# A change to a kernel

A Trainium2 kernel in Tile. Each change is traced through the code before it is run; then its result is given, and at the end why.

## The inputs

From the reference program:

~~~python
kernel_name = 'mk_perceiver_d2_seqx_r4_71cb23'
~~~

The reference program's inputs, by name, type and shape:

~~~text
x: float32 [2, 256, 256]
ctx_512: float32 [2, 4096, 128]
L0_xattn_Wq: float32 [256, 256]
L0_xattn_Wkv: float32 [512, 128]
L0_xattn_Wo: float32 [256, 256]
L0_attn_conv_w: float32 [256, 1, 4]
L0_attn_conv_b: float32 [256]
L0_attn_A: float32 [256, 16]
L0_attn_Bp_w: float32 [16, 256]
L0_attn_Bp_b: float32 [16]
L0_attn_Cp_w: float32 [16, 256]
L0_attn_Cp_b: float32 [16]
L0_attn_D: float32 [256]
L0_attn_gate_w: float32 [256, 256]
L0_attn_gate_b: float32 [256]
L0_attn_out_w: float32 [256, 256]
L0_attn_out_b: float32 [256]
L0_attn_ln_g: float32 [256]
L0_attn_ln_b: float32 [256]
L0_ffn_w_freq_real: float32 [256, 256]
L0_ffn_w_freq_imag: float32 [256, 256]
L0_ffn_bias: float32 [256]
L1_xattn_Wq: float32 [256, 256]
L1_xattn_bq: float32 [256]
L1_xattn_Wk: float32 [128, 256]
L1_xattn_bk: float32 [256]
L1_xattn_Wv: float32 [128, 256]
L1_xattn_bv: float32 [256]
L1_attn_wq: float32 [256, 256]
L1_attn_bq: float32 [256]
L1_attn_wk: float32 [256, 256]
L1_attn_bk: float32 [256]
L1_attn_wv: float32 [256, 256]
L1_attn_bv: float32 [256]
L1_attn_wo: float32 [256, 256]
L1_attn_bo: float32 [256]
L1_ffn_W1: float32 [8, 1024, 256]
L1_ffn_W2: float32 [8, 256, 1024]
L1_ffn_Wr: float32 [8, 256]
~~~

## The kernel

This version passes the check below. Parts that the changes do not touch are left out, as marked.

~~~python
import math
from contextlib import ExitStack
from itertools import chain
import concourse.bass as bass
import concourse.tile as tile
from concourse import mybir
from concourse.masks import make_identity
F32 = mybir.dt.float32
AF = mybir.ActivationFunctionType
ALU = mybir.AluOpType
AX = mybir.AxisListType
P = 128
B, NQ, D = 2, 256, 256
NT = B * NQ // P
NC, CD = 4096, 128
H, DH = 16, 16
NG = 4
VW = DH + 1
NS = 16
E, FF = 8, 1024
NF = FF // P
TOP_Q = min(NQ, max(1, int(math.log(NQ))))
TOP_E = 2
EPS = 1e-5
BOUND = 1e30
LOWEST = -3.0e38
ORDER = "".join(
# ... lines 28 to 40 left out
def perceiver(tc: tile.TileContext, d: dict, out: bass.AP):
    with ExitStack() as ctx:
        again = layers(ctx, tc, d, out, general=False)
    with tc.If(again > 0):
        with ExitStack() as ctx:
            layers(ctx, tc, d, out, general=True)
def layers(ctx: ExitStack, tc: tile.TileContext, d: dict, out: bass.AP, general: bool):
    nc = tc.nc
    pool = lambda name, bufs: tc.tile_pool(name=name, bufs=bufs)
    const = ctx.enter_context(pool("const", 1))
    acts = ctx.enter_context(pool("acts", 1))
    small = ctx.enter_context(pool("small", 4))
    big = ctx.enter_context(pool("big", 1))
    first_banks = ExitStack()
    psum = lambda name, bufs: first_banks.enter_context(
        tc.tile_pool(name=name, bufs=bufs, space=bass.MemoryType.PSUM)
    )
    ps2, ps1, psa = psum("ps2", 3), psum("ps1", 1), psum("psa", 1)
    def bank(name):
        return ps1.tile([P, 512], F32, tag="bank", name=name)
    def large(tag, name):
        return big.tile([P, 4096], F32, tag=tag, name=name)
    def banks(name):
        return ps2.tile([P, 2, 512], F32, tag="banks", name=name)
    ident = const.tile([P, P], F32, tag="ident", name="ident")
    make_identity(nc, ident)
    negm = const.tile([P, 2, 4, 32], F32, tag="negm", name="negm")
    nc.gpsimd.memset(negm, 0.0)
    def load(name, shape, src, eng=None):
        t = const.tile(shape, F32, tag=name, name=name)
        (eng or nc.sync).dma_start(out=t, in_=src)
        return t
    def load_w(name, eng=None):
        src = d[name]
        k, n = src.shape
        return load(name, [P, k // P, n], src.rearrange("(c p) n -> p c n", p=P), eng)
# ... lines 77 to 79 left out
    one0 = const.tile([P, 1], F32, tag="one0", name="one0")
# ... lines 81 to 84 left out
    def load_ctxT(b, c, eng):
        s = slice(c * NC // 4, (c + 1) * NC // 4)
        eng.dma_start(out=ctxT[b][:, s], in_=d["ctxT"][b, :, s])
# ... lines 88 to 92 left out
    cols = const.tile([P, 2, d["cols"].shape[1]], F32, tag="cols", name="cols")
    wo0, bcw, gate_w, out_w, x1_wq, x1_wkT, x1_wv, a1_wq, a1_wk, a1_wv, a1_wo, wr = (
        const.tile([P, d[n].shape[0] // P, d[n].shape[1]], F32, tag=n, name=n)
# ... lines 96 to 100 left out
    bcb = const.tile([P, 2 * NS], F32, tag="l0_bcb", name="l0_bcb")
    nrow = d["rows"].shape[0]
    rows = const.tile([P, nrow, D], F32, tag="rows", name="rows")
    a1_qb = const.tile([P, NG], F32, tag="a1_qb", name="a1_qb")
    a1_kb = const.tile([P, NG], F32, tag="a1_kb", name="a1_kb")
    def late(t, *src):
        def load(behind):
            nc.gpsimd.tensor_copy(t[:, 0, :1] if len(t.shape) == 3 else t[:, :1], behind)
            for o, i in src:
                nc.gpsimd.dma_start(out=o, in_=i)
        return load
    def ctxT1(c):
        o = ctxT[1][:, c * NC // 4 : (c + 1) * NC // 4]
        return late(o, (o, d["ctxT"][1, :, c * NC // 4 : (c + 1) * NC // 4]))
    LATE = [ctxT1(c) for c in range(4)] + [
# ... lines 116 to 133 left out
        def __init__(self, engine):
            self.engine = engine
        def __getattr__(self, name):
            def call(*args, **kw):
                i = getattr(self.engine, name)(*args, **kw)
                return tc.keep_in_program_order(i) if in_order[0] else i
            return call
    te, ve, se = Engine(nc.tensor), Engine(nc.vector), Engine(nc.scalar)
    def rstd_of(mv):
        n = mv.shape[1]
        r = small.tile([P, n], F32, tag="rstd", name="rstd")
        ve.tensor_scalar_add(r, mv[:, :, 1], EPS)
        ve.reciprocal(r, r)
        yield
        se.activation(r, r, AF.Sqrt)
        yield
        return r
    def rstd_by_vector(mv):
        n = mv.shape[1]
        v = small.tile([P, n], F32, tag="rstd", name="var")
        r = small.tile([P, n], F32, tag="rstd", name="rstd")
        t = small.tile([P, n], F32, tag="rstd", name="rt")
        ve.tensor_scalar_add(v, mv[:, :, 1], EPS)
        i32 = mybir.dt.int32
        ve.tensor_scalar(r.bitcast(i32), v.bitcast(i32), -0.5, float(0x5F3759DF), ALU.mult, ALU.add)
        yield
        for _ in range(4):
            ve.scalar_tensor_tensor(t, r, -0.5, r, ALU.mult, ALU.mult)
            ve.tensor_mul(t, t, v)
            ve.scalar_tensor_tensor(r, t, 1.5, r, ALU.add, ALU.mult)
            yield
        return r
    def normalised(src, dst, rstd_of=rstd_of):
        n = src.shape[1]
        st = small.tile([P, n, 6], F32, tag="bnst", name="bnst")
        mv = small.tile([P, n, 2], F32, tag="bnmv", name="bnmv")
# ... lines 170 to 174 left out
        for t in range(n):
            ve.tensor_scalar(
                dst[:, t, :], src[:, t, :], mv[:, t, 0:1], r[:, t : t + 1], ALU.subtract, ALU.mult
            )
            yield
    def turned(src, dst, ps):
        for c in range(2):
            for t in range(2):
                te.transpose(
                    ps[:, c * NQ + t * P : c * NQ + (t + 1) * P], src[:, t, c * P : (c + 1) * P], ident
                )
        yield
        se.copy(dst.rearrange("p c n -> p (c n)"), ps)
        yield
    XN = lambda b: acts.tile([P, 2, D], F32, tag=f"xn{b}", name=f"xn{b}")
    XNT = lambda b: acts.tile([P, 2, NQ], F32, tag=f"xnT{b}", name=f"xnT{b}")
    def of(b):
        return x[:, 2 * b : 2 * b + 2, :]
    def project(ps, w, cs, src):
        for c in range(2):
            te.matmul(ps, lhsT=w[:, c, cs], rhs=src[:, c, :], start=(c == 0), stop=(c == 1))
    def project_rows(ps, src, t, w):
        for c in range(2):
            te.matmul(
                ps, lhsT=src[:, c, t * P : (t + 1) * P], rhs=w[:, c, :], start=(c == 0), stop=(c == 1)
            )
    def lowest_of(m, negm):
        for qt in range(2):
            ve.tensor_scalar_mul(negm[:, qt, :, 0], m(qt), -1.0)
    def lower(q, negm, ps):
        for qt in range(2):
            te.transpose(
                ps[:, qt * P : (qt + 1) * P], negm[:, qt, :, :].rearrange("p j r -> p (j r)"), ident
            )
        yield
        ve.tensor_tensor(q, q, ps[:, :NQ], ALU.add)
        yield
    def add_rows(b, src, w, bank):
        srcT = XNT(b)
        yield from turned(src, srcT, bank("ps_tr"))
        ps = bank("ps_wo")
        for t in range(2):
            project_rows(ps[:, t * D : (t + 1) * D], srcT, t, w)
            yield
        ve.tensor_tensor(of(b), of(b), ps.rearrange("p (t e) -> p t e", t=2), ALU.add)
        yield
    NB = 2 * E - 1
    ALWAYS = E + 4
    DIRECT = 3
    STORED = ALWAYS - 2
    route = ctx.enter_context(pool("route", 1))
    above = route.tile([P, P], F32, tag="above", name="above")
    ones = route.tile([P, P], F32, tag="ones", name="ones")
    first_slot = route.tile([P, E], F32, tag="first_slot", name="first_slot")
    rank = route.tile([P, E], F32, tag="rank", name="rank")
    further = route.tile([P, E - 1], F32, tag="further", name="further")
    dram = ctx.enter_context(tc.tile_pool(name="dram", bufs=1, space=bass.MemoryType.DRAM))
    x_slots = dram.tile([NB * P, D], F32, tag="x_slots", name="x_slots")
    y_slots = dram.tile([STORED * P, D], F32, tag="y_slots", name="y_slots")
# ... lines 234 to 246 left out
    spectral = const.tile([P, 2, D], F32, tag="l0_wk", name="spectral")
    decay = const.tile([P, 2, NS], F32, tag="decay", name="decay")
    sp, U, STATE = {}, {}, {}
    def spectral_loads():
        m = large("K0", "sp").rearrange("p (i c n) -> p i c n", i=8, c=2)
        for i, name in enumerate(("wr", "wi", "cos", "sin", "ncos", "reT", "nimT")):
            sp[name] = m[:, i, :, :]
            if i < 4:
                nc.sync.dma_start(out=sp[name], in_=d["l0_" + name].rearrange("(c p) n -> p c n", p=P))
    def spectral_matrix(bank):
        def product(terms, dst, scale):
            ps = bank("ps_f")
            for i in range(2):
                for n, (l, r) in enumerate(terms):
                    for c in range(2):
                        te.matmul(
                            ps[:, i * D : (i + 1) * D], lhsT=l[:, c, i * P : (i + 1) * P], rhs=r[:, c, :],
                            start=(n == 0 and c == 0), stop=(n == len(terms) - 1 and c == 1),
                        )
                    yield
            se.mul(dst.rearrange("p i n -> p (i n)"), ps, scale)
            yield
# ... lines 269 to 275 left out
    qk_b = const.tile([P, 4], F32, tag="qk_b", name="qk_b")
    def context_maps(bank):
        ps = bank("ps_wqT")
# ... lines 279 to 286 left out
        ps = bank("ps_maps")
# ... lines 288 to 307 left out
    def state_prologue(b, bank):
        yield from add_rows(b, O[b], wo0, bank)
        xn = XN(b)
        yield from normalised(of(b), xn, rstd_of if b else rstd_by_vector)
        xnT = XNT(b)
        yield from turned(xn, xnT, bank("ps_tr"))
        yield
        main = large("P", "states") if b else big.tile([P, 4368], F32, tag="V0", name="states")
# ... lines 316 to 338 left out
        for c in range(2):
            for k in range(1, 4):
                ve.scalar_tensor_tensor(
                    u[:, c, k:], xnT[:, c, : NQ - k], cols[:, c, CONV_W + 3 - k : CONV_W + 4 - k], u[:, c, k:],
                    ALU.mult, ALU.add,
                )
                yield
        if b == 0:
            minus = small.tile([P, 2, 2], F32, tag="minus", name="minus")
# ... lines 348 to 352 left out
            ):
# ... lines 354 to 360 left out
                for c in range(2):
                    ve.scalar_tensor_tensor(o[:, c, :], z[:, c, :], cols[:, c, col : col + 1], e[:, c, :], ALU.add, ALU.mult)
                yield
        else:
# ... lines 365 to 372 left out
        ps = bank("ps_ut")
# ... lines 374 to 389 left out
    def state_loop(b, bank, by_vector):
# ... lines 391 to 393 left out
        IN = {}
        def weighted(n):
            for t in range(2):
                se.mul(a["ub"][n % 2][:, t, :], ut[:, t, :], bcT[:, t, n : n + 1])
        def into(n):
            IN[n] = bank("ps_in")
            for t in range(2):
                for c in range(2):
                    te.transpose(
                        IN[n][:, c * NQ + t * P : c * NQ + (t + 1) * P],
                        a["ub"][n % 2][:, t, c * P : (c + 1) * P], ident,
                    )
        def scan(n):
            for c in range(2):
                ve.tensor_tensor_scan(
                    a["h"][n % 3][:, c, :], decay[:, c, n : n + 1].to_broadcast([P, NQ]),
                    IN[n][:, c * NQ : (c + 1) * NQ], 0.0, ALU.mult, ALU.add,
                )
        def outof(n):
# ... lines 413 to 419 left out
            for t in range(2):
# ... lines 421 to 423 left out
                elif n:
                    ve.scalar_tensor_tensor(yT[:, t, :], o, w, yT[:, t, :], ALU.mult, ALU.add)
                else:
                    ve.tensor_scalar_mul(yT[:, t, :], o, w)
        def summed(n):
            if by_vector < 2:
                te.matmul(yps[:, :D], lhsT=ident, rhs=a["hc"][n % 2], start=(n == 0), stop=(n == NS - 1))
# ... lines 431 to 460 left out
    def state_epilogue(b, bank):
# ... lines 462 to 467 left out
        ps = bank("ps_y0")
# ... lines 469 to 474 left out
        for c in range(2):
            ve.scalar_tensor_tensor(
                y[:, c, :], a["u"][:, c, :], cols[:, c, SKIP : SKIP + 1], ps[:, c * NQ : (c + 1) * NQ],
                ALU.mult, ALU.add,
            )
            yield
        ve.tensor_mul(y, y, a["gT"])
        yield
        st = small.tile([P, 2, 6], F32, tag="bnst", name="bnst")
        mv = small.tile([P, 2, 2], F32, tag="bnmv", name="bnmv")
        ps = bank("ps_z")
# ... lines 486 to 497 left out
        for t in range(2):
            ve.scalar_tensor_tensor(
                zg[:, t, :], zs[t], mv[:, t, 0:1], rows[:, LN_G, :], ALU.subtract, ALU.mult
            )
            ve.scalar_tensor_tensor(
                x[:, 2 * b + t, :], zg[:, t, :], r[:, t : t + 1], x[:, 2 * b + t, :], ALU.mult, ALU.add
            )
            yield
    def spectral_layer(b, bank):
        xn = XN(b)
        yield from normalised(of(b), xn)
        xnT = XNT(b)
# ... lines 510 to 512 left out
        ps = bank("ps_s")
# ... lines 514 to 519 left out
    def context_rows(b):
        nat[b] = large("K0" if b else "Q", f"nat{b}").rearrange("p (k c) -> p k c", c=CD)
        nc.sync.dma_start(out=nat[b], in_=d["ctx"][b].rearrange("(k p) c -> p k c", p=P))
    def context_scores(b, bank):
        xn = XN(b)
        yield from normalised(of(b), xn)
        xnT = XNT(b)
        yield from turned(xn, xnT, bank("ps_tr"))
        qk = XN(b)[:, 0, :]
        ps = bank("ps_qk")
        for c in range(2):
# ... lines 531 to 534 left out
        qb = small.tile([P, 2], F32, tag="qb", name="qb")
        ps = bank("ps_qb")
# ... lines 537 to 546 left out
        rec = small.tile([P, 2], F32, tag="rec", name="rec")
        X1[b] = pr, rec
        exps = []
        def scores(t):
            p = pr[t]
            mp = small.tile([P, NC // 512], F32, tag="mp1", name="mp1")
            for c in range(NC // 512):
# ... lines 554 to 556 left out
                yield
                ve.tensor_scalar(p[:, s], ps, 1.0, None, ALU.mult, ALU.max, accum_out=mp[:, c : c + 1])
                yield
                if c % 2 and exps:
                    exps.pop(0)()
                    yield
            m = small.tile([P, 1], F32, tag="m1", name="m1")
            ve.reduce_max(m, mp, axis=AX.X)
            ve.tensor_add(m, m, qb[:, t : t + 1])
            nb = small.tile([P, 1], F32, tag="nb", name="nb")
            ve.tensor_sub(nb, qb[:, t : t + 1], m)
            parts = small.tile([P, 4], F32, tag="rsp", name="rsp")
# ... lines 569 to 580 left out
        for t in range(2):
            ve.reduce_sum(rec[:, t : t + 1], parts[t], axis=AX.X)
        ve.reciprocal(rec, rec)
        yield
    def context_sums(b, bank):
# ... lines 586 to 588 left out
        waiting = None
        def weigh(k2, pT):
            for c in range(2):
                k = 2 * k2 + c
                te.matmul(
                    av[:, :NQ], lhsT=nat[b][:, k, :], rhs=pT[:, c, :], start=(k == 0), stop=(k == NC // P - 1)
                )
# ... lines 596 to 618 left out
        ps = bank("ps_o1")
# ... lines 620 to 625 left out
        for t in range(2):
            ve.scalar_tensor_tensor(
                x[:, 2 * b + t, :], ps[:, t * D : (t + 1) * D], rec[:, t : t + 1], x[:, 2 * b + t, :],
                ALU.mult, ALU.add,
            )
        yield
    def self_attention(b, bank):
        xn = XN(b)
        yield from normalised(of(b), xn)
        xnT = XNT(b)
        yield from turned(xn, xnT, bank("ps_tr"))
        exps = large("P" if b else "K1", "aexps")
        rest = big.tile([P, 4368], F32, tag="V0" if b else "V1", name="arest")
        QT = [rest[:, g * NQ : (g + 1) * NQ] for g in range(NG)]
        KT = [rest[:, (NG + g) * NQ : (NG + g + 1) * NQ] for g in range(NG)]
        sums = [rest[:, (2 * NG + g) * NQ : (2 * NG + g + 1) * NQ] for g in range(NG)]
        at = 3 * NG * NQ
        nv = H * VW
        vt = rest[:, at : at + 2 * (nv + 16)].rearrange("p (k r) -> p k r", k=2)
        at += 2 * (nv + 16)
# ... lines 646 to 648 left out
        for g in range(NG):
# ... lines 650 to 653 left out
            yield
            ve.tensor_scalar(QT[g], ps[:, :NQ], a1_qb[:, g : g + 1], DH**-0.5, ALU.add, ALU.mult)
            se.activation(KT[g], ps[:, NQ:], AF.Identity, bias=a1_kb[:, g : g + 1])
            yield
        heads = vt[:, :, :nv].rearrange("p k (h r) -> p k h r", r=VW)
        nc.gpsimd.memset(vt[:, :, nv:], 0.0)
        nc.gpsimd.memset(heads[:, :, :, DH], 1.0)
        ps = bank("ps_av")
# ... lines 662 to 672 left out
        def first(g, j0):
            ps = [bank("ps_am") for _ in range(2)]
            def half(qt):
                for jj in range(2):
                    r = slice(32 * (j0 + jj), 32 * (j0 + jj) + 32)
                    te.matmul(
                        ps[jj][:, qt * NQ : (qt + 1) * NQ], lhsT=QT[g][r, qt * P : (qt + 1) * P], rhs=KT[g][r, :],
                        start=True, stop=True,
                    )
            def done():
                for jj in range(2):
                    ve.reduce_max(
                        m[:, :, 4 * g + j0 + jj], ps[jj].rearrange("p (q k) -> p q k", q=2), axis=AX.X
                    )
                    yield
# ... lines 688 to 690 left out
            def half(kc):
                for jj in range(2):
                    r = slice(32 * (j0 + jj), 32 * (j0 + jj) + 32)
                    te.matmul(
                        sc[jj][:, kc * NQ : (kc + 1) * NQ], lhsT=KT[g][r, kc * P : (kc + 1) * P], rhs=QT[g][r, :],
                        start=True, stop=True,
                    )
            def done():
                for jj in range(2):
                    se.activation(p[:, j0 + jj, :], sc[jj], AF.Exp)
                    yield
            return half, done
        def weigh(g, p):
            av = bank("aav")
            for kc in range(2):
                for j in range(4):
                    te.matmul(
                        av[32 * j : 32 * j + 32, :NQ],
                        lhsT=vt[:, kc, (4 * g + j) * VW : (4 * g + j) * VW + 32],
                        rhs=p[:, j, kc * NQ : (kc + 1) * NQ],
                        start=(kc == 0),
# ... lines 712 to 717 left out
        mask = small.tile([P, 2, H], F32, tag="mask", name="mask")
        o_all = acts.tile([P, 2, D], F32, tag=f"O{b}", name="aO")
        tail = small.tile([H, 8], F32, tag="lowest", name="lowest")
        nc.gpsimd.memset(tail, LOWEST)
        def choice():
# ... lines 723 to 730 left out
            top = small.tile([H, 8], F32, tag="top", name="top")
            ve.max(top, mt)
            ve.memset(top[:, TOP_Q:], LOWEST)
            left = rest[:H, : NQ + 8]
# ... lines 735 to 741 left out
            ve.tensor_copy(mask, ps[:, : 2 * H].rearrange("p (q h) -> p q h", q=2))
            yield
        def chosen(g):
            ps = bank("ps_ao")
            for qt in range(2):
                te.transpose(ps[:, qt * P : (qt + 1) * P], sums[g][:, qt * P : (qt + 1) * P], ident)
            yield
            o = ps[:, : 2 * P].rearrange("p (q j r) -> p q j r", q=2, r=32)
            f = small.tile([P, 2, 4], F32, tag="af", name="af")
            ve.reciprocal(f, o[:, :, :, DH])
            ve.tensor_mul(f, f, mask[:, :, 4 * g : 4 * g + 4])
            ve.tensor_tensor(
                o_all[:, :, 4 * DH * g : 4 * DH * (g + 1)].rearrange("p q (j r) -> p q j r", r=DH),
                o[:, :, :, :DH],
                f.unsqueeze(3).to_broadcast([P, 2, 4, DH]),
                ALU.mult,
            )
        choosing = choice()
        for n in range(NG + 3):
            one_pass, other = n < NG, 0 <= n - 2 < NG
            for jm, js in ((2, 0), (0, 2)):
                a = first(n, jm) if one_pass else None
                w = second(n - 2, js, pe(n - 2)) if other else None
                for half in range(2):
                    if a:
                        a[0](half)
                    if w:
                        w[0](half)
                if a or w:
                    yield
                if w:
                    yield from w[1]()
                if a:
                    yield from a[1]()
                if jm == 2 and 0 <= n - 1 < NG:
                    yield from lower(QT[n - 1], neg, bank("ps_negm"))
                for _ in range(2 if n >= NG else 0):
                    yield next(choosing, None)
            if one_pass:
                lowest_of(lambda qt: m[:, qt, 4 * n : 4 * n + 4], neg)
                yield
            if 0 <= n - 3:
                yield from weigh(n - 3, pe(n - 3))
            if n == NG:
                ve.tensor_tensor(of(b), of(b), rows[:, A1_BO, :].unsqueeze(1).to_broadcast([P, 2, D]), ALU.add)
                yield
            if n == NG + 1:
                yield from chosen(0)
                yield
            if n == NG + 2:
                for g in range(1, NG):
                    yield from chosen(g)
                    yield
        for _ in choosing:
            yield
        yield from add_rows(b, o_all, a1_wo, bank)
    head = large("V1", "head")
    xn = head[:, : NT * D].rearrange("p (t e) -> p t e", t=NT)
    xnT = head[:, NT * D : 2 * NT * D].rearrange("p (c n) -> p c n", c=2)
    for _ in normalised(x, xn):
        pass
    for c in range(2):
        ps = bank("ps_tr")
        for t in range(NT):
            nc.tensor.transpose(ps[:, t * P : (t + 1) * P], xn[:, t, c * P : (c + 1) * P], ident)
        if c:
            nc.scalar.copy(xnT[:, c, :], ps)
        else:
            nc.vector.tensor_copy(xnT[:, c, :], ps)
    O = [acts.tile([P, 2, D], F32, tag=f"O{b}", name=f"O{b}") for b in range(B)]
    layer0 = ExitStack()
    one = layer0.enter_context(pool("l0x", 1))
    qk = large("Q", "qk")
    QT = [qk[:, g * NT * P : (g + 1) * NT * P] for g in range(NG)]
    KCS = [qk[:, (NG + i) * 512 : (NG + i + 1) * 512] for i in range(4)]
    def queries(g):
        ps = bank("ps_q")
        for c in range(2):
            te.matmul(ps, lhsT=wq0[:, c, g * P : (g + 1) * P], rhs=xnT[:, c, :], start=(c == 0), stop=(c == 1))
        ve.tensor_scalar_mul(QT[g], ps, DH**-0.5)
    groups = [(b, g) for b in range(B) for g in range(NG)]
    NK = NC // P
    STEPS = NK // 2
    HW = 8 * VW
    chunks = NC // 512
    seen = chunks if general else 1
    VT, KC, AV = {}, {}, {}
    wkc = one.tile([P, H * DH], F32, tag="wkc", name="wkc")
    nc.gpsimd.tensor_copy(
        wkc.rearrange("p (h r) -> p h r", r=DH),
        wk0[:, 0, :].rearrange("p (h r) -> p h r", r=32)[:, :, 1 : 1 + DH],
    )
    KB = [large(f"K{i}", f"KB{i}") for i in range(3)]
    def blank(i, c, copy):
        copy(KB[i][:, c * 1024 : (c + 1) * 1024], one0.to_broadcast([P, 1024]))
    def keys(h2, c):
        b, half = divmod(h2, 2)
        ps = bank("ps_k")
        te.matmul(
            ps, lhsT=wkc[:, half * P : (half + 1) * P], rhs=ctxT[b][:, c * 512 : (c + 1) * 512],
            start=True, stop=True,
        )
        KC[h2, c] = KCS[(h2 * chunks + c) % 4]
        ve.tensor_copy(KC[h2, c], ps)
    def place(G, c):
        kc = KC[G // 2, c]
        for j in range(4):
            at = 64 * (G % 2) + 16 * j
            (nc.scalar if G == 1 else nc.sync).dma_start(
                out=KB[G % 3][32 * j + 1 : 32 * j + 1 + DH, c * 512 : (c + 1) * 512], in_=kc[at : at + DH, :]
            )
    def values_of(h2, k4):
        b, half = divmod(h2, 2)
        if k4 == 0:
            vt = big.tile([P, NK * HW + 16], F32, tag=f"V{half}", name="V")
            nc.gpsimd.memset(vt[:, NK * HW :], 0.0)
            nc.gpsimd.memset(vt[:, : NK * HW].rearrange("p (k r) -> p k r", r=VW)[:, :, DH], 1.0)
            VT[h2] = vt
        ps = bank("ps_v")
        for c in range(4):
            k = (4 * k4 + c) * P
            te.matmul(
                ps[:, c * P : (c + 1) * P],
                lhsT=ctxT[b][:, k : k + P],
                rhs=wv0[:, 0, half * P : (half + 1) * P],
                start=True,
                stop=True,
            )
        ve.tensor_copy(
            VT[h2][:, 4 * k4 * HW : 4 * (k4 + 1) * HW].rearrange("p (k r) -> p k r", r=VW)[:, :, :DH],
            ps.rearrange("p (k r) -> p k r", r=DH),
        )
    def greatest(G):
        b, g = groups[G]
        mp = small.tile([P, 2, 4, seen], F32, tag="mp", name="mp")
        for c in range(seen):
            for qt in range(2):
                two = [banks("ps_1") for _ in range(2)]
                for j in range(4):
                    r = slice(32 * j, 32 * j + 32)
                    te.matmul(
                        two[j // 2][:, j % 2, :],
                        lhsT=QT[g][r, (2 * b + qt) * P : (2 * b + qt + 1) * P],
                        rhs=KB[G % 3][r, c * 512 : (c + 1) * 512],
                        start=True,
                        stop=True,
                    )
                for k in range(2):
                    ve.reduce_max(mp[:, qt, 2 * k : 2 * k + 2, c], two[k], axis=AX.X)
                yield
        m = mp[:, :, :, 0]
        if seen > 1:
            m = small.tile([P, 2, 4], F32, tag="m", name="m")
            ve.reduce_max(m, mp, axis=AX.X)
        lowest_of(lambda qt: m[:, qt, :], negm)
        yield
        for _ in lower(QT[g][:, b * NQ : (b + 1) * NQ], negm, bank("ps_negm")):
            pass
    def scores(n, p):
        G, kp = divmod(n, STEPS)
        b, g = groups[G]
        two = [banks("ps_2") for _ in range(2)]
        for c in range(2):
            k = (2 * kp + c) * P
            for j in range(4):
                r = slice(32 * j, 32 * j + 32)
                te.matmul(
                    two[j // 2][:, j % 2, c * NQ : (c + 1) * NQ],
                    lhsT=KB[G % 3][r, k : k + P],
                    rhs=QT[g][r, b * NQ : (b + 1) * NQ],
                    start=True,
                    stop=True,
                )
        for k in range(2):
            se.activation(p[:, 2 * k : 2 * k + 2, :], two[k], AF.Exp)
    def weigh(n, p):
        G, kp = divmod(n, STEPS)
        b, g = groups[G]
        vt = VT[2 * b + g // 2]
        if kp == 0:
            AV[G] = psa.tile([P, 512], F32, tag="av", name="av")
        for c in range(2):
            for j in range(4):
                at = (2 * kp + c) * HW + (4 * (g % 2) + j) * VW
                te.matmul(
                    AV[G][32 * j : 32 * j + 32, :NQ],
                    lhsT=vt[:, at : at + 32],
                    rhs=p[:, j, c * NQ : (c + 1) * NQ],
                    start=(kp == 0 and c == 0),
                    stop=(kp == STEPS - 1 and c == 1),
                )
        if kp == STEPS - 1:
            av = AV[G]
            AV[G] = XNT(1)[:, 0, :] if G % 2 else one.tile([P, NQ], F32, tag="av", name="av")
            ve.tensor_copy(AV[G], av[:, :NQ])
    def finished(G):
        b, g = groups[G]
        ps = bank("ps_o")
        for qt in range(2):
            te.transpose(ps[:, qt * P : (qt + 1) * P], AV[G][:, qt * P : (qt + 1) * P], ident)
        o = ps[:, : 2 * P].rearrange("p (q j r) -> p q j r", q=2, r=32)
        if not general:
            near = XN(0)[:, 0, : 8 * VW].rearrange("p (q j r) -> p q j r", q=2, r=VW)
            ve.tensor_single_scalar(near, o[:, :, :, :VW], BOUND, ALU.is_le)
            ve.scalar_tensor_tensor(near, o[:, :, :, :VW], -BOUND, near, ALU.is_ge, ALU.mult)
            ve.tensor_reduce(bounded[:, G : G + 1], near, axis=AX.XYZ, op=ALU.min)
        f = small.tile([P, 2, 4], F32, tag="af", name="f")
        ve.reciprocal(f, o[:, :, :, DH])
        ve.tensor_tensor(
            O[b][:, :, 4 * DH * g : 4 * DH * (g + 1)].rearrange("p q (j r) -> p q j r", r=DH),
            o[:, :, :, :DH],
            f.unsqueeze(3).to_broadcast([P, 2, 4, DH]),
            ALU.mult,
        )
    NM = STEPS * len(groups)
    exps = large("P", "exps")
    P_OF = lambda n: exps[:, n % 2 * 2048 : (n % 2 + 1) * 2048].rearrange("p (j n) -> p j n", j=4)
    made = {}
    def at(n, *what):
        made.setdefault(n, []).append(what)
    for h2 in range(B * 2):
        for c in range(chunks):
            n = max(2 * c - 4, -1) if h2 == 0 else 2 * STEPS * h2 - 16 + 2 * c
            if (h2, c) != (0, 0):
                at(n, keys, h2, c)
                at(n, place, 2 * h2, c)
            else:
                at(n, keys, h2, c)
            at(n + (1 if h2 else 4), place, 2 * h2 + 1, c)
        for k4 in range(NK // 4):
            at(2 * k4 - 1 if h2 == 0 else 2 * STEPS * (h2 - 1) + (STEPS + 1 if h2 == 1 else 2) + 2 * k4, values_of, h2, k4)
    for g in range(1, NG):
        at(4 * g - 1, queries, g)
    for c in range(4):
        at(c, blank, 1, c, ve.tensor_copy)
        at(4 + c, blank, 2, c, ve.tensor_copy)
    bounded = const.tile([P, len(groups)], F32, tag="bounded", name="bounded")
    queries(0)
    for c in range(4):
        blank(0, c, nc.scalar.copy)
    ps = bank("ps_k")
    nc.tensor.matmul(ps, lhsT=wk0[:, 0, :P], rhs=ctxT[0][:, :512], start=True, stop=True)
    nc.scalar.activation(KB[0][:, :512], ps, AF.Identity, bias=one0)
    if general:
        for f in LATE:
            f(xn[:, 0, :1])
        route_constants(O[1][:, 0, :])
        for i in (1, 2):
            for c in range(4):
                blank(i, c, ve.tensor_copy)
        for g in range(1, NG):
            queries(g)
        for G in range(len(groups)):
            if G % 2 == 0:
                for c in range(chunks):
                    keys(G // 2, c)
                    for k in range(2):
                        if (G, c, k) != (0, 0, 0):
                            place(G + k, c)
                for k4 in range(NK // 4):
                    values_of(G // 2, k4)
            for _ in greatest(G):
                pass
            for n in range(G * STEPS, (G + 1) * STEPS):
                scores(n, P_OF(n))
                weigh(n, P_OF(n))
            finished(G)
        spectral_loads()
    else:
        for i, f in enumerate(LATE):
            at(20 + i, lambda f=f: f(KCS[0][:, :1]))
        at(50, route_constants, O[1][:, 0, :])
        at(NM - STEPS - 4, spectral_loads)
        in_order[0] = True
        for _ in greatest(0):
            pass
        for f, *what in made[-1]:
            f(*what)
        nxt = None
        for n in range(NM):
            G, i = divmod(n, STEPS)
            scores(n, P_OF(n))
            for f, *what in made.get(n, ()):
                f(*what)
            if n:
                weigh(n - 1, P_OF(n - 1))
            if i == 3 and G:
                finished(G - 1)
            if i == 9 and G + 1 < len(groups):
                nxt = greatest(G + 1)
            if i >= 9 and nxt:
                next(nxt, None)
        weigh(NM - 1, P_OF(NM - 1))
        finished(len(groups) - 1)
        in_order[0] = False
    first_banks.close()
    post = ctx.enter_context(tc.tile_pool(name="post", bufs=8, space=bass.MemoryType.PSUM))
    def bank(name):
        return post.tile([P, 512], F32, tag="s", name=name)
    HOMES = ("ctx0", "ctx1", "Q", "K0", "K2", "K1", "V1")
    weights = []
    def experts(e):
        w = large(HOMES[len(weights) % len(HOMES)], "w")
        w1 = w[:, : 2 * FF].rearrange("p (c f) -> p c f", c=2)
        w2 = w[:, 2 * FF :].rearrange("p (c o) -> p c o", c=NF)
        if isinstance(e, int):
            s1, s2 = d["moe_w1"][e], d["moe_w2"][e]
        else:
            s1 = d["moe_w1"][bass.ds(e, 1)].rearrange("o k f -> (o k) f")
            s2 = d["moe_w2"][bass.ds(e, 1)].rearrange("o k f -> (o k) f")
        nc.sync.dma_start(out=w1, in_=s1.rearrange("(c p) f -> p c f", p=P))
        nc.sync.dma_start(out=w2, in_=s2.rearrange("(c p) o -> p c o", p=P))
        weights.append((w1, w2))
    LOADED = len(HOMES)
    xn5 = const.tile([P, NT, D], F32, tag="l0_wq", name="xn5")
    count = const.tile([P, P], F32, tag="l0_wv", name="count")
    nc.gpsimd.iota(count, pattern=[[1, P]], base=1, channel_multiplier=0, allow_small_or_imprecise_dtypes=True)
    logits = const.tile([P, NT, E], F32, tag="logits", name="logits")
    def router(b, bank):
        yield from normalised(of(b), xn5[:, 2 * b : 2 * b + 2, :])
        xnT = XNT(b)
        yield from turned(xn5[:, 2 * b : 2 * b + 2, :], xnT, bank("ps_tr"))
        ps = bank("ps_r")
        for t in range(2):
            project_rows(ps[:, t * E : (t + 1) * E], xnT, t, wr)
        yield
        ve.tensor_copy(logits[:, 2 * b : 2 * b + 2, :], ps[:, : 2 * E].rearrange("p (t e) -> p t e", e=E))
        yield
    def later(*what):
        for f, *at in what:
            f(*at)
        yield
    streams = {
        "a": chain(
            state_prologue(1, bank), state_loop(1, bank, 1), state_epilogue(1, bank),
            spectral_layer(1, bank), later((context_rows, 1)), context_scores(1, bank),
            context_sums(1, bank), self_attention(1, bank), router(1, bank),
        ),
        "b": chain(
            state_prologue(0, bank), state_loop(0, bank, 2), state_epilogue(0, bank), spectral_layer(0, bank),
            later((context_rows, 0)), context_scores(0, bank), context_sums(0, bank),
            self_attention(0, bank), router(0, bank),
        ),
        "m": spectral_matrix(bank),
    }
    in_order[0] = True
    for which in "" if general else ORDER:
        next(streams[which], None)
    for which in "mba":
        for _ in streams[which]:
            pass
    for stream in streams.values():
        assert next(stream, stream) is stream
    layer0.close()
    for e in range(LOADED):
        experts(e)
    in_order[0] = False
    with pool("ffn", 1) as one:
        gathered = large("P", "gathered")
        room = big.tile([P, 4368], F32, tag="V0", name="room")
        warm = small.tile([P, 1], F32, tag="warm", name="warm")
        nc.scalar.activation(warm, xn5[:, NT - 1, :1], AF.Exp, scale=0.0)
        picked = one.tile([P, NT + 1, E], F32, tag="picked", name="picked")
        nc.vector.memset(picked[:, NT, :], 0.0)
        def at_work(n):
            ps = bank("ps_work")
            for _ in range(n):
                te.matmul(ps[:, :D], lhsT=ident, rhs=rows[:, LN_G, :], start=True, stop=True)
        over_t = lambda t: t.unsqueeze(1).to_broadcast([P, NT, E])
        over_e = lambda t: t.unsqueeze(2).to_broadcast([P, NT, E])
        lg = logits
        best = one.tile([P, TOP_E, NT], F32, tag="best", name="best")
        sel = one.tile([P, TOP_E, NT, E], F32, tag="sel", name="sel")
        rest = one.tile([P, NT, E], F32, tag="rest", name="rest")
        f = one.tile([P, NT], F32, tag="fr", name="fr")
        for i in range(TOP_E):
            of_these = rest if i else lg
            nc.vector.reduce_max(best[:, i, :], of_these, axis=AX.X)
            nc.vector.tensor_tensor(sel[:, i, :, :], of_these, over_e(best[:, i, :]), ALU.is_equal)
            nc.vector.tensor_tensor(sel[:, i, :, :], sel[:, i, :, :], over_t(rank), ALU.mult)
            nc.vector.reduce_max(f, sel[:, i, :, :], axis=AX.X)
            nc.vector.tensor_tensor(sel[:, i, :, :], over_t(rank), over_e(f), ALU.is_equal)
            if i + 1 < TOP_E:
                nc.vector.scalar_tensor_tensor(rest, sel[:, i, :, :], LOWEST, lg, ALU.mult, ALU.add)
        nc.vector.tensor_add(picked[:, :NT, :], sel[:, 0, :, :], sel[:, 1, :, :])
        in_order[0] = True
        at_work(4)
        ps = bank("ps_n")
        te.matmul(
            ps[:, : (NT + 1) * E], lhsT=above, rhs=picked.rearrange("p t e -> p (t e)"), start=True, stop=False
        )
        for t in range(NT):
            te.matmul(
                ps[:, (t + 1) * E : (NT + 1) * E].rearrange("p (t e) -> p t e", e=E), lhsT=ones,
                rhs=picked[:, t : t + 1, :].to_broadcast([P, NT - t, E]), start=False, stop=(t == NT - 1),
            )
        at_work(4)
        pos = ps[:, : NT * E].rearrange("p (t e) -> p t e", e=E)
        num = ps[:, NT * E : (NT + 1) * E]
        xs, xT, hT = {}, {}, {}
        def turn_to(k, ps):
            xT[k] = room[:, 2816 + k % 3 * D : 2816 + (k % 3 + 1) * D].rearrange("p (c n) -> p c n", c=2)
            nc.vector.tensor_copy(xT[k], ps[:, : 2 * P].rearrange("p (c n) -> p c n", c=2))
        number = one.tile([P, NT, E], F32, tag="number", name="number")
        nc.vector.scalar_tensor_tensor(number, pos, 1.0, picked[:, :NT, :], ALU.add, ALU.mult)
        def direct(k):
            S = gathered[:, 2048 + k * 512 : 2048 + (k + 1) * 512].rearrange("p (t n) -> p t n", t=NT)
            for t in range(NT):
                nc.vector.tensor_single_scalar(S[:, t, :], count, number[:, t, k : k + 1], ALU.is_equal)
            ps = bank("ps_xs")
            for c in range(2):
                for t in range(NT):
                    te.matmul(
                        ps[:, c * P : (c + 1) * P], lhsT=xn5[:, t, c * P : (c + 1) * P], rhs=S[:, t, :],
                        start=(t == 0), stop=(t == NT - 1),
                    )
            turn_to(k, ps)
        direct(0)
        in_order[0] = False
        more = one.tile([P, E], F32, tag="more", name="more")
# ... lines 1162 to 1164 left out
        upto = one.tile([P, E], F32, tag="upto", name="upto")
        nc.vector.tensor_tensor_scan(upto, ones[:, :E], more, 0.0, ALU.mult, ALU.add)
        away = one.tile([P, E], F32, tag="away", name="away")
        nc.vector.tensor_sub(away, upto, more)
        nc.vector.tensor_scalar(away, away, float(P), float((E - 1) * P), ALU.mult, ALU.add)
        nc.vector.tensor_sub(away, away, first_slot)
        slot = one.tile([P, NT, E], F32, tag="slot", name="slot")
        nc.vector.scalar_tensor_tensor(slot, pos, float(P), over_t(away), ALU.is_ge, ALU.mult)
        nc.vector.tensor_add(slot, slot, pos)
        nc.vector.tensor_add(slot, slot, over_t(first_slot))
        two = one.tile([P, TOP_E, NT, E], F32, tag="two", name="two")
        nc.vector.tensor_tensor(two, sel, slot.unsqueeze(1).to_broadcast([P, TOP_E, NT, E]), ALU.mult)
        both = one.tile([P, TOP_E, NT], F32, tag="both", name="both")
        nc.vector.reduce_sum(both, two, axis=AX.X)
        at = one.tile([P, TOP_E, NT], mybir.dt.int32, tag="at", name="at")
        nc.vector.tensor_copy(at, both)
        scattered = []
        for t in range(NT):
            for i in range(TOP_E):
                w = nc.gpsimd.indirect_dma_start(
                    out=x_slots, out_offset=bass.IndirectOffsetOnAxis(ap=at[:, i, t : t + 1], axis=0),
                    in_=xn5[:, t, :], in_offset=None,
                )
                for other in scattered:
                    tc.declare_no_dep(w.ins, other.ins, reason="no two tokens and choices share a slot")
                scattered.append(w)
        for k in range(1, DIRECT):
            direct(k)
        before = one.tile([P, E - 1, E], F32, tag="before", name="before")
        nc.vector.tensor_tensor(
            before,
            upto.unsqueeze(1).to_broadcast([P, E - 1, E]),
            further.unsqueeze(2).to_broadcast([P, E - 1, E]),
            ALU.is_le,
        )
        who = one.tile([P, E - 1], F32, tag="who", name="who")
        nc.vector.reduce_sum(who, before, axis=AX.X)
        unbounded = const.tile([P, 1], mybir.dt.int32, tag="unbounded", name="unbounded")
        def again():
            return nc.values_load(unbounded[0:1, :], min_val=0, max_val=P + E)
        if not general:
            few = small.tile([P, 2], F32, tag="few", name="few")
            nc.vector.tensor_reduce(few[:, :1], bounded, axis=AX.X, op=ALU.min)
            ps = bank("ps_few")
            nc.tensor.matmul(ps[:, :1], lhsT=ones, rhs=few[:, :1], start=True, stop=True)
            nc.vector.tensor_scalar(few[:, :1], ps[:, :1], -1.0, float(P), ALU.mult, ALU.add)
            nc.vector.tensor_scalar(few[:, 1:], upto[:, E - 1 :], float(ALWAYS - E), 0.0, ALU.subtract, ALU.max)
            nc.vector.tensor_tensor(unbounded, few[:, :1], few[:, 1:], ALU.add)
        whoi = one.tile([P, E - 1], mybir.dt.int32, tag="whoi", name="whoi")
        nc.vector.tensor_scalar_min(whoi, who, float(E - 1))
        mx = best[:, 0, :]
        pe = one.tile([P, NT, E], F32, tag="pe", name="pe")
        nc.vector.tensor_tensor(pe, lg, mx.unsqueeze(2).to_broadcast([P, NT, E]), ALU.subtract)
        nc.scalar.activation(pe, pe, AF.Exp)
        share = one.tile([P, TOP_E, NT], F32, tag="share", name="share")
# ... lines 1220 to 1222 left out
        sm = small.tile([P, NT], F32, tag="rsm", name="rsm")
        nc.vector.reduce_sum(sm, pe, axis=AX.X)
        nc.vector.reciprocal(sm, sm)
        nc.vector.tensor_mul(share, share, sm.unsqueeze(1).to_broadcast([P, TOP_E, NT]))
        rs = small.tile([P, NT], F32, tag="rs2", name="rs2")
# ... lines 1228 to 1230 left out
        known = one.tile([P, TOP_E, NT], mybir.dt.int32, tag="known", name="known")
        nc.vector.tensor_scalar_min(known, both, float(STORED * P - 1))
        kept = one.tile([P, TOP_E, NT], F32, tag="kept", name="kept")
        nc.vector.scalar_tensor_tensor(kept, both, float(STORED * P), share, ALU.is_lt, ALU.mult)
        def fetch(k):
            xs[k] = room[:, 2048 + k % 3 * D : 2048 + (k % 3 + 1) * D]
            nc.scalar.dma_start(out=xs[k], in_=x_slots[k * P : (k + 1) * P, :])
        def turn(k):
            ps = bank("ps_xs")
            for c in range(2):
                nc.tensor.transpose(ps[:, c * P : (c + 1) * P], xs[k][:, c * P : (c + 1) * P], ident)
            turn_to(k, ps)
# ... lines 1243 to 1256 left out
        Y, SHARES = {}, {}
# ... lines 1258 to 1270 left out
        def shares(k):
            m = [gathered[:, 2048 + i * 512 : 2048 + (i + 1) * 512].rearrange("p (t n) -> p t n", t=NT) for i in range(2)]
            rel = small.tile([P, TOP_E, NT], F32, tag="rel", name="rel")
            nc.vector.tensor_scalar_add(rel, both, float(1 - k * P))
            for i in range(TOP_E):
                for t in range(NT):
                    nc.vector.tensor_scalar(
                        m[i][:, t, :], count, rel[:, i, t : t + 1], share[:, i, t : t + 1], ALU.is_equal, ALU.mult
                    )
            nc.vector.tensor_tensor(m[0], m[0], m[1], ALU.add)
# ... lines 1281 to 1285 left out
        def combine(ks):
            ps = [bank("ps_c") for _ in range(NT)]
            for k in ks:
                for t in range(NT):
                    nc.tensor.matmul(
                        ps[t][:, :D], lhsT=SHARES[k][:, t * P : (t + 1) * P], rhs=Y[k],
                        start=(k == ks[0]), stop=(k == ks[-1]),
                    )
            for t in range(NT):
                ve.tensor_tensor(x[:, t, :], x[:, t, :], ps[t][:, :D], ALU.add)
        def collect(i, t):
            row = gathered[:, (i * NT + t) * D : (i * NT + t + 1) * D]
            nc.gpsimd.indirect_dma_start(
                out=row, out_offset=None, in_=y_slots,
                in_offset=bass.IndirectOffsetOnAxis(ap=known[:, i, t : t + 1], axis=0),
            )
            def added():
                ve.scalar_tensor_tensor(x[:, t, :], row, kept[:, i, t : t + 1], x[:, t, :], ALU.mult, ALU.add)
            return added
        def expert_of(k):
            return nc.values_load(
                whoi[0:1, k - E : k - E + 1], engines=[mybir.EngineType.SP], min_val=0, max_val=E - 1
            )
        def blocks(k0, k1, behind):
            for k in range(max(k0, DIRECT), min(k0 + 4, k1)):
                fetch(k)
            for k in range(max(k0, DIRECT), k0 + 2):
                turn(k)
            hidden(k0)
# ... lines 1315 to 1323 left out
        def next_weights(k):
            e = k + LOADED
            if e < ALWAYS:
                experts(e if e < E else expert_of(e))
            if k == STORED - 3:
                shares(STORED)
                shares(STORED + 1)
            if k == STORED - 1:
                rows_of.extend(collect(i, t) for i in range(TOP_E) for t in range(NT))
        def write():
            for t in range(NT):
                (nc.scalar if t % 2 else nc.sync).dma_start(out=out[t * P : (t + 1) * P, :], in_=x[:, t, :])
# ... lines 1336 to 1348 left out
        def add_up(k):
            shares(k)
            combine((k,))
        blocks(ALWAYS, NB, add_up)
        write()
def _laid_out(i):
    import numpy as np
    f = np.float32
    T = lambda a: np.ascontiguousarray(np.asarray(a).T)
    def quadrants(wT):
        w = np.asarray(wT).reshape(-1, H, DH)
        o = np.zeros((w.shape[0], H, 32), f)
        o[:, :, 1 : 1 + DH] = w
        return o.reshape(w.shape[0], H * 32)
    def quadrant_columns(v, first):
        o = np.zeros((NG, 4, 32), f)
        o[:, :, 0] = first
        o[:, :, 1 : 1 + DH] = np.asarray(v).reshape(NG, 4, DH)
        return np.ascontiguousarray(o.reshape(NG, P).T)
# ... lines 1368 to 1373 left out
    return {
# ... lines 1375 to 1382 left out
        "cols": np.concatenate(
# ... lines 1384 to 1389 left out
            ],
            axis=1,
        ),
        "l0_bcw": np.concatenate([T(i["L0_attn_Bp_w"]), T(i["L0_attn_Cp_w"])], axis=1),
        "l0_bcb": np.concatenate([i["L0_attn_Bp_b"], i["L0_attn_Cp_b"]]).reshape(2 * NS, 1),
        "l0_gate_w": T(i["L0_attn_gate_w"]),
# ... lines 1396 to 1422 left out
def kernel(**inputs):
# ... lines 1424 to 1428 left out
    for name, a in _laid_out(inputs).items():
        a = np.ascontiguousarray(a)
        arrays[f"in_{name}"] = a
        aps[name] = nc.dram_tensor(f"in_{name}", a.shape, mybir.dt.from_np(a.dtype), kind="ExternalInput").ap()
    out = nc.dram_tensor("out_x", (B * NQ, D), F32, kind="ExternalOutput").ap()
# ... lines 1434 to 1438 left out
~~~

## The check

Each version is built for the chip and then run in the instruction-level simulator with its race detector on. The run must end, and the outputs must be finite and agree with the reference within bounds. A version can fail by a data race, a semaphore race, a deadlock, NaN or inf, wrong values, a read of memory that it has not written, or a refusal by the build. The simulator fills memory that was never written with NaN and refuses most reads of bytes that still belong to an earlier tile. Tile gives a tile its slot at its first write; tiles of one tag take their slots in the order in which the code first writes them, while other ready work may be reordered; a deadlock over slots is found when the kernel is built.

## Change 1, to the kernel above

~~~diff
--- before.py
+++ after.py
@@ -939,12 +939,13 @@
         ps = bank("ps_o")
         for qt in range(2):
             te.transpose(ps[:, qt * P : (qt + 1) * P], AV[G][:, qt * P : (qt + 1) * P], ident)
-        o = ps[:, : 2 * P].rearrange("p (q j r) -> p q j r", q=2, r=32)
+        o = ps[:, : 2 * P].rearrange("p (q j r) -> p q j r", q=2, r=32)[:, :, :, :VW]
         if not general:
-            near = XN(0)[:, 0, : 8 * VW].rearrange("p (q j r) -> p q j r", q=2, r=VW)
-            ve.tensor_single_scalar(near, o[:, :, :, :VW], BOUND, ALU.is_le)
-            ve.scalar_tensor_tensor(near, o[:, :, :, :VW], -BOUND, near, ALU.is_ge, ALU.mult)
-            ve.tensor_reduce(bounded[:, G : G + 1], near, axis=AX.XYZ, op=ALU.min)
+            whole, o = o, XN(0)[:, 0, : 8 * VW].rearrange("p (q j r) -> p q j r", q=2, r=VW)
+            ve.tensor_scalar(o, whole, BOUND, -BOUND, ALU.min, ALU.max)
+            same = XN(0)[:, 1, : 8 * VW].rearrange("p (q j r) -> p q j r", q=2, r=VW)
+            ve.tensor_tensor(same, o, whole, ALU.is_equal)
+            ve.tensor_reduce(bounded[:, G : G + 1], same, axis=AX.XYZ, op=ALU.min)
         f = small.tile([P, 2, 4], F32, tag="af", name="f")
         ve.reciprocal(f, o[:, :, :, DH])
         ve.tensor_tensor(
~~~

### Trace

1. The single hunk, in `finished(G)`:
   - `o` is now sliced to `[:, :, :, :VW]` on both paths: shape [128, 2, 4, 17] over PSUM tile `ps` (tag `bank`, pool `ps1`, 1 buf).
   - For `not general`, `whole` keeps the PSUM view and `o` is rebound to a new tile `XN(0)`, view `[:, 0, :136]`. A clamp to ±`BOUND` writes it.
   - A second `XN(0)` call gives `same`, view `[:, 1, :136]`, written by `is_equal` of `o` and `whole`. `bounded[:, G]` is reduced from `same`.
   - The unchanged `reciprocal` and final `tensor_tensor` now read `o` from SBUF instead of PSUM.

2. The tag. `XN = lambda b: acts.tile([P, 2, D], F32, tag=f"xn{b}", name=f"xn{b}")` makes a new tile at every call, and `acts = ctx.enter_context(pool("acts", 1))` gives tag `xn0` one slot of 2 × 256 × 4 = 2048 bytes per partition. The old code called `XN(0)` once per `finished`. The new code calls it twice: tile A behind `o`, tile B behind `same`. The indices `[:, 0, ...]` and `[:, 1, ...]` pick halves of two different tiles, not two halves of one tile. Each tile needs the whole slot.

3. First trip that reaches the hunk. The `general=False` pass is built first. With `STEPS = NK // 2` = 16, `if i == 3 and G: finished(G - 1)` first fires at n = 19, calling `finished(0)`. The accesses in code order:
   - v1 `ve.tensor_scalar(o, whole, BOUND, -BOUND, ALU.min, ALU.max)`: first write of A, so A takes the one slot.
   - v2 `ve.tensor_tensor(same, o, whole, ALU.is_equal)`: reads A and is the first write of B.
   - v3 `ve.tensor_reduce(bounded[:, G : G + 1], same, ...)`: reads B.
   - v4 `ve.reciprocal(f, o[:, :, :, DH])`: reads A.
   - v5 the final `ve.tensor_tensor(O[b][...], o[:, :, :, :DH], ...)`: reads A.

4. Can B get a slot? B needs the slot at v2. The slot is freed when A is released, and A's release depends on all its accessors: v1, v2, v4 and v5. v2 is itself one of them. So v2 waits for the slot, the slot waits for A's release, and A's release waits for v2. Moving v4 and v5 ahead of v2 would not help, because v2 reads A in the same instruction that first writes B. No second slot exists under `bufs` = 1. The cycle holds on every schedule, and a deadlock over slots is found when the kernel is built.

5. Other trips. `finished(1)` to `finished(6)` fire at n = 35, 51, ..., 115, and `finished(len(groups) - 1)` with G = 7 follows the loop of `NM` = 128 steps. Each makes another pair of `xn0` tiles with the same cycle. The one at G = 0 is met first.

6. Does anything refuse the new instructions before scheduling? v1 reads one PSUM tensor and writes fp32 SBUF, with two immediates. v2 has one SBUF input and one PSUM input. The Trainium skill, page "PSUM — Partial Sum Buffer", allows a VectorE instruction at most one tensor input from PSUM, and v2 has exactly one. All operands are fp32, start at partition 0 and have shape [128, 2, 4, 17]: 8 × 17 = 136 elements fit a row of 256. With only one SBUF input, v2 cannot have two SBUF inputs in different quadrants. No new tag is added, so SBUF use does not grow.

7. Written bytes. The two transposes fill `ps[:, :256]` from `AV[G][:, :256]`, which covers `whole`. v1 writes all 136 elements of A's view before v2, v4 and v5 read them, and v2 writes all 136 elements that v3 reads. No read falls on unwritten memory.

8. Values, had the kernel built. Within ±1e30 the clamp returns its input, so `same` is 1 and `O[b]` is unchanged. Outside the bound, `same` is 0, `bounded` drops and `again` triggers the general pass. On that pass the slice to 17 still holds index `DH` = 16 and `:DH`, so its results are the same as before. The last reader of `ps` becomes v2, and Tile tracks that release for the next `bank` tile.

9. Weighing. Operands, shapes, written bytes and values all close. One fault stands, and it is certain: `ve.tensor_tensor(same, o, whole, ALU.is_equal)` reads one `xn0` tile while first writing another in a one-slot tag. The build is expected to stop on this slot deadlock, before any simulation runs.

Verdict before the run: it deadlocks (chance of passing: 3 in 100).

### Result

The version deadlocked.

~~~text
DeadlockException: Deadlock detected!
Tile V_1283 (needed by I-1284, InstMemset from kernel.py::857) is waiting for a slot of tag 'V0' of pool 'big' (bufs=1); all of that tag's slots are held by V_223.
Tile count_3693 (needed by I-3694, InstIota from kernel.py::1059) is waiting for a slot of tag 'l0_wv' of pool 'const' (bufs=1); all of that tag's slots are held by l0_wv_99.
Tile sp_3254 (needed by I-3255, InstDMACopy from kernel.py::255) is waiting for a slot of tag 'K0' of pool 'big' (bufs=1); all of that tag's slots are held by KB0_174.
Tile w_5721 (needed by I-5722, InstDMACopy from kernel.py::1053) is waiting for a slot of tag 'ctx0' of pool 'big' (bufs=1); all of that tag's slots are held by ctxT0_95.
Tile nat0_4481 (needed by I-4482, InstDMACopy from kernel.py::522) is waiting for a slot of tag 'Q' of pool 'big' (bufs=1); all of that tag's slots are held by qk_171.
Tile V_2171 (needed by I-2172, InstMemset from kernel.py::857) is waiting for a slot of tag 'V1' of pool 'big' (bufs=1); all of that tag's slots are held by V_749.
Tile w_5724 (needed by I-5725, InstDMACopy from kernel.py::1053) is waiting for a slot of tag 'ctx1' of pool 'big' (bufs=1); all of that tag's slots are held by ctxT1_96.
Tile xn0_829 (needed by I-830, InstTensorTensor from kernel.py::138) is waiting for a slot of tag 'xn0' (without tag= or offset=, a tile's tag is its name) of pool 'acts' (bufs=1); all of that tag's slots are held by xn0_827.
Tile ps_k_847 (needed by I-848, InstMatmult from kernel.py::138) is waiting for a slot of tag 'bank' of pool 'ps1' (bufs=1); all of that tag's slots are held by ps_o_824.
If the tiles on a line above must be live at the same time, raise bufs= for their tag or give some of them another tag.
  line 1435, in kernel: with tile.TileContext(nc) as tc:
~~~

## Trying a fix

Step 4 of the trace found this fault: `xn0_829`, needed by InstTensorTensor I-830, is tile B, and `xn0_827`, which holds the only slot, is tile A. One `XN(0)` call must supply both halves; the message's other waiting tiles are first written later in the code.

~~~diff
--- before.py
+++ after.py
@@ -942,7 +942,8 @@
         o = ps[:, : 2 * P].rearrange("p (q j r) -> p q j r", q=2, r=32)[:, :, :, :VW]
         if not general:
-            whole, o = o, XN(0)[:, 0, : 8 * VW].rearrange("p (q j r) -> p q j r", q=2, r=VW)
+            held = XN(0)
+            whole, o = o, held[:, 0, : 8 * VW].rearrange("p (q j r) -> p q j r", q=2, r=VW)
             ve.tensor_scalar(o, whole, BOUND, -BOUND, ALU.min, ALU.max)
-            same = XN(0)[:, 1, : 8 * VW].rearrange("p (q j r) -> p q j r", q=2, r=VW)
+            same = held[:, 1, : 8 * VW].rearrange("p (q j r) -> p q j r", q=2, r=VW)
             ve.tensor_tensor(same, o, whole, ALU.is_equal)
             ve.tensor_reduce(bounded[:, G : G + 1], same, axis=AX.XYZ, op=ALU.min)
~~~

Each `finished(G)` now makes one `xn0` tile. Its halves start at elements 0 and 256, and each view uses 136 of 256 elements, so the views are disjoint and the 2048-byte slot suffices. The next `xn0` tile waits only for the reduction, reciprocal and product of the earlier call. The clamp leaves bounded values unchanged. A fault hidden behind the deadlock remains possible but unlikely. Chance of passing: 94 in 100.

The patched version passed the check.

The run confirms that one `xn0` tile per `finished` removes the deadlock and that the outputs stay within bounds; the patched version was not run on a chip. It does not show that any value exceeded `BOUND`. The patch cures the fault for the check and gives up no part of the change. "waits only for the reduction, reciprocal and product" names the last uses; the release depends on all five accessors, but the clamp and the comparison come before the reduction in any case. "Each `finished(G)` now makes one `xn0` tile" holds for the `general=False` pass only, since with `general=True` it makes none. Nor must one call supply both halves: as the message says, a second slot or another tag for `same` would also end this wait, if SBUF has room.

## Why change 1 failed

Two tiles of one tag with `bufs` = 1 cannot be live together, and an instruction that reads one while first writing the other needs both. The rule comes from Tile's slot allocation, which the build's message bears out. Before the change, `finished` called `XN(0)` once with `general=False`, and both comparisons and the reduction used that one tile, so one slot was enough.

On a chip. The build stops while the instructions are being ordered, so no program exists and nothing reaches a chip.

The trace in hindsight. Step 4 decided it, on the ground laid in step 2, and both hold. Step 8 leans on a left-out line for the value that `layers` returns as `again`, and its remark that v2 becomes the last reader of `ps` holds for the `general=False` pass only: with `general=True` the reciprocal and the final product still read it, so the last point of step 1 is limited in the same way. The failing version reached scheduling with no earlier refusal, as step 6 expected, and steps 7 and 8 were not run in it. The patched version keeps the same three instructions and passes in the simulator, but that run does not show whether any value exceeded the bound or the general pass was taken.

To carry over. When a change indexes a helper such as `XN(0)` twice, check whether each call makes a new tile, and count the tiles of that tag that must be live together against `bufs`. An instruction that reads one tile and first writes another of the same one-slot tag cannot be scheduled.
